# A change to a kernel

A Trainium2 kernel in raw Bass. Each change is traced through the code before it is run; then its result is given, and at the end why.

## The inputs

From the reference program:

~~~python
kernel_name = 'mk_conv_preact_d2_conv_nchw384_5fe62c'
_drawn_inputs = setup_inputs
def setup_inputs(seed: int = 0):
    np.random.seed(seed)
    _w = jnp.asarray
    def _rec_inputs():
        import jax
        import jax.numpy as jnp
        _gk = jax.random.key(seed)
        x = -0.0001836 + 1 * jax.random.normal(jax.random.fold_in(_gk, 1), (8, 384, 128, 128), jnp.float32)
        return x
    x = _rec_inputs()
    def _L0_conv_setup():
        import jax, jax.numpy as jnp
        import numpy as np
        from jax import lax
        C = 384
        key = jax.random.key(seed)
        k1, k2 = jax.random.split(key)
        x = jax.random.normal(k1, (16, C, 128, 128), dtype=jnp.float32)
        k = jax.random.normal(k2, (C, 1, 3, 3), dtype=jnp.float32)
        return {'x': x, 'k': k}
    _L0_conv_all = _L0_conv_setup()
    _L0_conv_in = {k: v for k, v in _L0_conv_all.items() if k in ('k', )}
    del _L0_conv_all
    def _L1_conv_setup():
        import jax, jax.numpy as jnp
        import numpy as np
        STRIDE = 1
        PAD = 3
        def _dwconv(x, w, stride, pad):
            C = x.shape[1]
            return jax.lax.conv_general_dilated(x, w, window_strides=(stride, stride), padding=[(pad, pad), (pad, pad)], dimension_numbers=('NCHW', 'OIHW', 'NCHW'), feature_group_count=C)
        key = jax.random.key(seed)
        k1, k2 = jax.random.split(key)
        x = jax.random.normal(k1, (16, 384, 64, 64), dtype=jnp.float32)
        k_sz = 7
        fan_out = 1 * k_sz * k_sz
        std = np.sqrt(2.0 / fan_out).astype(np.float32)
        weight = jax.random.normal(k2, (384, 1, k_sz, k_sz), dtype=jnp.float32) * std
        return {'x': x, 'weight': weight}
    _L1_conv_all = _L1_conv_setup()
    _L1_conv_in = {k: v for k, v in _L1_conv_all.items() if k in ('weight', )}
    del _L1_conv_all
    return {
        "x": x,
        "L0_conv_k": _L0_conv_in["k"],
        "L1_conv_weight": _L1_conv_in["weight"],
    }
def setup_inputs(seed=0):
    import zlib
    import numpy as np
    out = dict(_drawn_inputs(seed))
    spreads = {}
    factors = {}
    for name, (base, spread) in spreads.items():
        noise = np.random.default_rng([zlib.crc32(name.encode()), seed]).standard_normal(out[name].shape)
        drawn = base * np.exp(spread * noise) if base else spread * noise
        out[name] = jnp.asarray(drawn.astype(out[name].dtype))
    for name, factor in factors.items():
        out[name] = (out[name] * factor).astype(out[name].dtype)
    return out
~~~

## The kernel

This version passes the check below.

~~~python
from contextlib import ExitStack
import concourse.bass as bass
from concourse import mybir
F32, F16, BF16 = mybir.dt.float32, mybir.dt.float16, mybir.dt.bfloat16
ALU = mybir.AluOpType
ACT = mybir.ActivationFunctionType
AXX = mybir.AxisListType.X
P = 128
W = 128
GC = 12
NI = 4
CC = 4
CPU_ = GC // CC
RING = 4
BODY = RING * CPU_
AHEAD = 6
CONV2 = 4
K1, K2 = 3, 7
P1 = W + 4
O1 = 2
P2 = W + 4
O2 = 4
L1 = NI * P1
L2 = NI * P2 + 4
BL = 32
NB = P // BL
WIN = 42
HALO = 5
EDGE = 36
TERMS = 3
KW = TERMS * WIN
LANDED = 16 * TERMS * NB
CUT = 4
ZS, WS = 64.0, 256.0
EPS = 1e-5
Q = 32
QW = Q + K1 - 1
V1P = Q + QW - 1
V1 = V1P * K1 * 2
B1 = P * K1 * 2
R1 = QW * K1 * 2
V2P = WIN + BL - 1
V2 = V2P * K2
B2 = BL * K2
def conv_program(nc, x, k1_in, k2_in, out):
    G = x.shape[1] // GC
    HALVES = x.shape[0] // NI
    UNITS = G * HALVES
    NCH = UNITS * CPU_
    GCH = HALVES * CPU_
    assert HALVES == 2 and NCH % BODY == 0 and NCH >= 3 * BODY
    v1_all = nc.dram_tensor("v1_all", (G, GC * V1), F16, kind="Internal").ap()
    v2_all = nc.dram_tensor("v2_all", (G, 2 * GC * V2), F16, kind="Internal").ap()
    rows1 = nc.dram_tensor("rows1", (G * GC, Q, R1), F16, kind="Internal").ap()
    rows2 = nc.dram_tensor("rows2", (G, 2 * GC, WIN, B2), F16, kind="Internal").ap()
    with ExitStack() as ctx:
        def sb(name, shape, dt):
            return ctx.enter_context(nc.sbuf_tensor(name, shape, dt))
        def sem(name):
            return ctx.enter_context(nc.semaphore(name))
        X = sb("X", [P, RING, GC, NI, W], F32)
        H1 = sb("H1", [P, 2, 2, CC, L1], F16)
        H2 = sb("H2", [P, 2, 2, CC, L2], F16)
        BT = sb("BT", [P, 2, NB, CC, L2], F16)
        Z = sb("Z", [P, NI, CC * W], F32)
        DUMP = sb("DUMP", [P, 2, CC * W], BF16)
        BAND1 = sb("BAND1", [P, GC, B1], F16)
        BAND2 = sb("BAND2", [P, 2, GC, B2], F16)
        BN = sb("BN", [P, CPU_, NI, 6], F32)
        MQ1 = sb("MQ1", [P, NI, 2], F32)
        SS = sb("SS", [P, CPU_, NI, 2], F32)
        ST = sb("ST", [P, 2, NI, 2], F32)
        TMP = sb("TMP", [P, 2, 6, NI], F32)
        RB = sb("RB", [P, 2, 2, 2, NI], F32)
        SC = sb("SC", [P, 2, G], F32)
        ONES1 = sb("ONES1", [P, P], F32)
        ONES2 = sb("ONES2", [P, P], F32)
        PS = ctx.enter_context(nc.psum_tensor("PS", [P, 8, 512], F32))
        PA, PB = PS[:, 0:4, :], PS[:, 4:8, :]
        PST = PS[:, CC - 1, 0:CPU_ * 2 * NI]
        wk = X[0:G, RING - 1, :, :, :].rearrange("g b c d -> g (b c d)")
        v1_sb = wk[:, 0:GC * V1 // 2].bitcast(F16)
        at = [GC * V1 // 2]
        def work(n):
            at[0] += n
            assert at[0] <= GC * NI * W
            return wk[:, at[0] - n:at[0]]
        NW1, NW2 = GC * K1 * K1, GC * K2 * K2
        w1_sb, w1_t = work(NW1), work(NW1)
        w2_sb, rot_a, rot_b = work(NW2), work(NW2), work(NW2)
        w2_sum = work(NW2)
        mx = work(2)
        inv = work(2)
        diag = work(2 * G)
        onesg = work(P)
        bt2 = BT[0:G, :, :, :, :].rearrange("g a b c d -> g (a b c d)")
        v2_sb = bt2[:, 0:2 * GC * V2]
        taps_loaded = [sem("taps_loaded1"), sem("taps_loaded2")]
        zeroed = sem("zeroed")
        prep = [sem("prep1"), sem("prep2")]
        scales_summed = sem("scales_summed")
        vectors_stored = [sem("vectors_stored1"), sem("vectors_stored2")]
        blocks_zeroed = sem("blocks_zeroed")
        passed = sem("passed")
        x_loaded = [sem(f"x_loaded{r}") for r in range(BODY)]
        stored = [sem(f"stored{r}") for r in range(BODY)]
        gathered = [sem(f"gathered{q}") for q in range(2)]
        rows1_cut = [sem("rows1_cut_first"), sem("rows1_cut_rest")]
        rows2_cut = [sem("rows2_cut_first"), sem("rows2_cut_rest")]
        band1_loaded = [sem(f"band1_loaded{c}") for c in range(CPU_)]
        band2_loaded = [sem(f"band2_loaded{k}") for k in range(2)]
        bn_done = sem("bn_done")
        mq_ready = sem("mq_ready")
        fin = [sem("fin1"), sem("fin2")]
        summed = [sem("summed1"), sem("summed2")]
        root = [sem("root1"), sem("root2")]
        normed = [sem("normed1"), sem("normed2")]
        hi_done = [sem("hi_done1"), sem("hi_done2")]
        lo_done = [sem("lo_done1"), sem("lo_done2")]
        conv1_done, conv2_done = sem("conv1_done"), sem("conv2_done")
        y_done = sem("y_done")
        squared = sem("squared")
        out_done = sem("out_done")
        PREP = (3 + 3 + 2 * K1 + 1, 3 * (K2 + 1) + 3 + 3 + 2 * K2 + 1)
        FIN = 10
        def ring(n):
            return (n // CPU_) % RING
        def xs(n, img):
            c = n % CPU_
            return X[:, ring(n), c * CC:(c + 1) * CC, img, :]
        def flat32(tile):
            dims = " ".join("abcdef"[:len(tile.shape) - 1])
            return tile.rearrange(f"p {dims} -> p ({dims})").bitcast(F32)
        def part(H, n, which, img, off, pitch):
            return H[:, n % 2, which, :, off + img * pitch:off + img * pitch + W]
        def banks2(n):
            return PA if n in (NCH - CONV2, NCH - CONV2 + 2) else PB
        def walk(eng, slot):
            for t in range(-5, BODY):
                slot(t, lambda n: n)
            with eng.Fori(1, NCH // BODY - 1) as i:
                for t in range(BODY):
                    slot(t + BODY, lambda n: n - BODY + i * BODY)
            for t in range(NCH - BODY, NCH + 6):
                slot(t, lambda n: n)
        def wait_apart(eng, semaphore, value):
            eng.wait_ge(semaphore, value)
            if not isinstance(value, int):
                eng.sem_inc(passed, 1)
        def real(n):
            return 0 <= n < NCH
        block = ctx.enter_context(nc.Block())
        @block.sync
        def _(sp):
            sp.dma_start(w1_sb, k1_in.rearrange("(g c) o i j -> g (c o i j)", c=GC)).then_inc(taps_loaded[0], 16)
            sp.dma_start(w2_sb, k2_in.rearrange("(g c) o i j -> g (c o i j)", c=GC)).then_inc(taps_loaded[1], 16)
            def cut1(g0, g1):
                sp.dma_start(rows1[g0 * GC:g1 * GC],
                             bass.AP(v1_all.tensor, g0 * GC * V1 + (Q - 1) * 2 * K1,
                                     [[V1, (g1 - g0) * GC], [-2 * K1, Q], [1, R1]])).then_inc(rows1_cut[g0 > 0], 16)
            def cut2(g0, g1):
                sp.dma_start(rows2[g0:g1].rearrange("g c r k -> (g c) r k"),
                             bass.AP(v2_all.tensor, g0 * 2 * GC * V2 + (WIN - 1) * K2,
                                     [[V2, (g1 - g0) * 2 * GC], [-K2, WIN], [1, B2]])).then_inc(rows2_cut[g0 > 0], 16)
            def window(b):
                top = b * BL - HALO
                lo_row, hi_row = (0, EDGE) if b == 0 else (P - EDGE, P) if b == NB - 1 else (top, top + WIN)
                return lo_row, hi_row, lo_row - top
            def gather(n, k):
                q, which = n % 2, (0, 1, 0)[k]
                for b in (0, 2, 1, 3):
                    lo_row, hi_row, r0 = window(b)
                    first = TERMS * r0 + k
                    sp.dma_start(BT[first:first + TERMS * (hi_row - lo_row - 1) + 1:TERMS, q, b, :, :],
                                 H2[lo_row:hi_row, q, which, :, :]).then_inc(gathered[q], 16)
            def load(n, at):
                c, half = n % CPU_, (n // CPU_) % HALVES
                ch0 = (at(n - n % GCH) // GCH) * GC + c * CC
                for img in range(NI):
                    src = x[half * NI + img, bass.ds(ch0, CC), :, :].rearrange("c h w -> h c w")
                    sp.dma_start(xs(n, img), src).then_inc(x_loaded[n % BODY], 16)
            def slot(t, at):
                n = t + 2
                if real(n) and n % GCH < CPU_:
                    c = n % CPU_
                    g = at(n - c) // GCH
                    if n >= GCH:
                        if n == GCH:
                            sp.wait_ge(rows1_cut[1], 16)
                        wait_apart(sp, conv1_done, at(n) - CPU_ + 1)
                    elif n == 0:
                        sp.wait_ge(rows1_cut[0], 16)
                        sp.wait_ge(zeroed, 8)
                    for q in range(P // Q):
                        m0, m1 = max(q * Q - 1, 0), min((q + 1) * Q + 1, P)
                        k0 = (m0 - (q * Q - 1)) * 2 * K1
                        sp.dma_start(BAND1[q * Q:(q + 1) * Q, c * CC:(c + 1) * CC, m0 * 2 * K1:m1 * 2 * K1],
                                     rows1[bass.ds(g * GC + c * CC, CC), :, k0:k0 + (m1 - m0) * 2 * K1]
                                     .rearrange("c r k -> r c k")).then_inc(band1_loaded[c], 16)
                n = t
                if real(n) and n % GCH == 0:
                    g = at(n) // GCH
                    half = (n // GCH) % 2
                    if n == 0:
                        sp.wait_ge(prep[1], PREP[1])
                        sp.dma_start(v2_all, v2_sb).then_inc(vectors_stored[1], 16)
                        sp.wait_ge(vectors_stored[1], 16)
                        cut2(0, CUT)
                        sp.wait_ge(rows2_cut[0], 16)
                    elif n >= 2 * GCH:
                        if n == 2 * GCH:
                            sp.wait_ge(rows2_cut[1], (G // CUT - 1) * 16)
                        wait_apart(sp, conv2_done, at(n) - GCH)
                    for k, which in enumerate((0, 0, 1)):
                        sp.dma_start(BAND2[k:KW:TERMS, half, :, :],
                                     rows2[bass.ds(g, 1), which * GC:(which + 1) * GC, :, :]
                                     .rearrange("g c r k -> r (g c) k")).then_inc(band2_loaded[half], 16)
                if 0 < t < G // CUT:
                    cut2(t * CUT, (t + 1) * CUT)
                n = t + AHEAD
                if real(n) and n >= AHEAD - 3:
                    if n // CPU_ == RING - 1:
                        sp.wait_ge(vectors_stored[0], 16)
                        sp.wait_ge(vectors_stored[1], 16)
                        sp.wait_ge(scales_summed, 2)
                    if n >= BODY:
                        wait_apart(sp, stored[n % BODY], (at(n - n % BODY) // BODY) * (16 * NI))
                    load(n, at)
                n = t - 3
                if real(n):
                    if n < 2:
                        sp.wait_ge(blocks_zeroed, 1)
                    else:
                        wait_apart(sp, conv2_done, at(n) - 1)
                    wait_apart(sp, hi_done[1], NI * at(n) + NI)
                    gather(n, 0)
                    gather(n, 2)
                    wait_apart(sp, lo_done[1], NI * at(n) + NI)
                    gather(n, 1)
            for n in range(AHEAD - 3):
                load(n, lambda m: m)
            sp.wait_ge(prep[0], PREP[0])
            sp.dma_start(v1_all, v1_sb).then_inc(vectors_stored[0], 16)
            sp.wait_ge(vectors_stored[0], 16)
            cut1(0, 1)
            cut1(1, G)
            walk(sp, slot)
            for place in range(BODY):
                sp.wait_ge(stored[place], NCH // BODY * 16 * NI)
        @block.vector
        def _(dve):
            v = nc.vector
            done = [0, 0]
            w1v = w1_t.rearrange("g (c i j) -> g c i j", c=GC, i=K1)
            sq = lambda a: a.rearrange("g (c i j) -> g c i j", c=GC, i=K2)
            v1v = v1_sb.rearrange("g (c p j s) -> g c p j s", c=GC, p=V1P, j=K1)
            v2v = v2_sb.rearrange("g (s c p j) -> g s c p j", s=2, c=GC, p=V2P)
            def step(layer, ins):
                done[layer] += 1
                ins.then_inc(prep[layer], 1)
            def settle(layer):
                dve.wait_ge(prep[layer], done[layer])
            def add_rotations():
                prev = w2_sb
                for turn in range(3):
                    rot = (rot_a, rot_b, rot_a)[turn]
                    for i in range(K2):
                        step(1, v.tensor_copy(sq(rot)[:, :, i, :], sq(prev)[:, :, :, K2 - 1 - i]))
                    settle(1)
                    step(1, v.tensor_tensor(w2_sum, w2_sb if turn == 0 else w2_sum, rot, ALU.add))
                    settle(1)
                    prev = rot
            def prepare(layer):
                w, t, wt = ((w1_sb, w1_t, w1_t), (w2_sum, rot_b, rot_b))[layer]
                m, r = mx[:, layer:layer + 1], inv[:, layer:layer + 1]
                step(layer, v.tensor_scalar(t, w, -1.0, None, ALU.mult))
                settle(layer)
                step(layer, v.tensor_tensor(t, t, w, ALU.max))
                settle(layer)
                step(layer, v.reduce_max(m, t, AXX))
                settle(layer)
                step(layer, v.tensor_scalar(m, m, 1e-30, None, ALU.max))
                settle(layer)
                step(layer, v.reciprocal(r, m))
                settle(layer)
                step(layer, v.tensor_scalar(wt, w, r, WS, ALU.mult, ALU.mult))
                d = diag[:, layer * G:(layer + 1) * G]
                dve.wait_ge(zeroed, 4)
                step(layer, v.tensor_scalar(d, d, m, None, ALU.mult))
                settle(layer)
                if layer == 0:
                    rows = [(v1v[:, :, Q + 1 - dy, :, 0], v1v[:, :, Q + 1 - dy, :, 1], w1v[:, :, dy, :])
                            for dy in range(K1)]
                else:
                    rows = [(v2v[:, 0, :, WIN - K1 - dy, :], v2v[:, 1, :, WIN - K1 - dy, :], sq(wt)[:, :, dy, :])
                            for dy in range(K2)]
                    dve.wait_ge(zeroed, 11)
                for hi, lo, taps in rows:
                    step(layer, v.tensor_copy(hi, taps))
                settle(layer)
                for hi, lo, taps in rows:
                    step(layer, v.tensor_tensor(lo, taps, hi, ALU.subtract))
                assert done[layer] == PREP[layer]
            def take_scales(layer):
                dve.wait_ge(scales_summed, layer + 1)
                step(layer, v.tensor_scalar(SC[:, layer, :], PS[:, 7, layer * G:(layer + 1) * G],
                                            (1.0, 0.25)[layer] / (ZS * WS), None, ALU.mult))
                settle(layer)
            dve.wait_ge(taps_loaded[0], 16)
            prepare(0)
            take_scales(0)
            def finish(layer, u0, u):
                f, tmp, rb = fin[layer], TMP[:, layer], RB[:, layer, u0 % 2]
                mean, msq = ST[:, layer, :, 0], ST[:, layer, :, 1]
                steps = [0]
                def nxt(ins, wait=True):
                    steps[0] += 1
                    ins.then_inc(f, 1)
                    if wait:
                        dve.wait_ge(f, u * FIN + steps[0])
                dve.wait_ge(summed[layer], u + 1)
                if layer == 0:
                    nxt(v.tensor_copy(ST[:, 0, :, :], PST[:, 0:2 * NI].rearrange("p (i s) -> p i s", s=2)))
                else:
                    nxt(v.tensor_reduce(ST[:, 1, :, :], PST.rearrange("p (c i s) -> p i s c", c=CPU_, s=2), AXX,
                                        ALU.add))
                nxt(v.tensor_tensor(tmp[:, 0], mean, mean, ALU.mult))
                nxt(v.tensor_tensor(tmp[:, 1], msq, tmp[:, 0], ALU.subtract))
                nxt(v.tensor_scalar(tmp[:, 2], tmp[:, 1], 0.0, EPS, ALU.max, ALU.add))
                dve.wait_ge(root[layer], u + 1)
                nxt(v.reciprocal(tmp[:, 4], tmp[:, 3]))
                nxt(v.tensor_tensor(tmp[:, 0], tmp[:, 2], tmp[:, 4], ALU.mult))
                nxt(v.tensor_tensor(tmp[:, 1], tmp[:, 0], tmp[:, 4], ALU.mult))
                nxt(v.tensor_scalar(tmp[:, 5], tmp[:, 1], -0.5, 1.5, ALU.mult, ALU.add))
                nxt(v.scalar_tensor_tensor(rb[:, 0], tmp[:, 4], ZS, tmp[:, 5], ALU.mult, ALU.mult))
                nxt(v.scalar_tensor_tensor(rb[:, 1], mean, -1.0, rb[:, 0], ALU.mult, ALU.mult))
                assert steps[0] == FIN
            def add_conv2(n, at):
                if real(n):
                    c = n % CPU_
                    g = at(n - n % GCH) // GCH
                    dve.wait_ge(conv2_done, at(n) + 1)
                    y = X[:, ring(n), c * CC:(c + 1) * CC, :, :].rearrange("p c i w -> p (c i w)")
                    v.scalar_tensor_tensor(y, banks2(n).rearrange("p b w -> p (b w)"),
                                           SC[:, 1, bass.ds(g, 1)], y, ALU.mult, ALU.add).then_inc(out_done, 1)
            def slot(t, at):
                n = t - 3
                if real(n) and n % CPU_ == 0:
                    finish(1, n // CPU_, at(n) // CPU_)
                n = t + 1
                if real(n) and n % CPU_ == 0:
                    finish(0, n // CPU_, at(n) // CPU_)
                if t == 1:
                    take_scales(1)
                if t <= NCH:
                    add_conv2(t - 5, at)
                n = t - 3
                if real(n):
                    for img in range(NI):
                        m = NI * at(n) + img
                        dve.wait_ge(normed[1], m + 1)
                        dve.wait_ge(hi_done[1], m + 1)
                        v.tensor_tensor(part(H2, n, 1, img, O2, P2),
                                        Z[:, img, :].rearrange("p (c w) -> p c w", c=CC),
                                        part(H2, n, 0, img, O2, P2), ALU.subtract).then_inc(lo_done[1], 1)
                n = t + 4
                if real(n):
                    c = n % CPU_
                    dve.wait_ge(x_loaded[n % BODY], (at(n - n % BODY) // BODY + 1) * (16 * NI))
                    for img in range(NI):
                        v.bn_stats(BN[:, c, img, :], xs(n, img)).then_inc(bn_done, 1)
                    if c == CPU_ - 1:
                        wait_apart(dve, bn_done, NI * at(n) + NI)
                        u = at(n - c) // CPU_
                        for img in range(NI):
                            v.bn_aggr(MQ1[:, img, :], BN[:, :, img, :]).then_inc(mq_ready, 1)
                        dve.wait_ge(mq_ready, u * (NI + 2) + NI)
                        v.tensor_tensor(TMP[:, 0, 0], MQ1[:, :, 0], MQ1[:, :, 0], ALU.mult).then_inc(mq_ready, 1)
                        dve.wait_ge(mq_ready, u * (NI + 2) + NI + 1)
                        v.tensor_tensor(MQ1[:, :, 1], MQ1[:, :, 1], TMP[:, 0, 0], ALU.add).then_inc(mq_ready, 1)
                n = t
                if real(n):
                    c = n % CPU_
                    g = at(n - n % GCH) // GCH
                    dve.wait_ge(conv1_done, at(n) + 1)
                    for img in range(NI):
                        v.scalar_tensor_tensor(xs(n, img), PA[:, :, img * W:(img + 1) * W],
                                               SC[:, 0, bass.ds(g, 1)], xs(n, img), ALU.mult, ALU.add,
                                               accum_out=SS[:, c, img, 0:1]).then_inc(y_done, 1)
                if t > NCH:
                    add_conv2(t - 5, at)
                if t == -1:
                    dve.wait_ge(taps_loaded[1], 16)
                    add_rotations()
                if t == 0:
                    prepare(1)
            walk(dve, slot)
        @block.scalar
        def _(act):
            def normalise2(n, at):
                m = NI * at(n)
                rb = RB[:, 1, (n // CPU_) % 2]
                for img in range(NI):
                    if real(n + 3):
                        act.wait_ge(lo_done[0], m + 3 * NI + img + 1)
                    else:
                        act.wait_ge(lo_done[1], m - NI + img + 1)
                    nc.scalar.activation(Z[:, img, :].rearrange("p (c w) -> p c w", c=CC), xs(n, img),
                                         ACT.Identity, bias=rb[:, 1, img:img + 1],
                                         scale=rb[:, 0, img:img + 1]).then_inc(normed[1], 1)
            def normalise1(n, img, at):
                m = NI * at(n)
                rb = RB[:, 0, (n // CPU_) % 2]
                if img == 0:
                    if n == 0:
                        act.wait_ge(zeroed, 9)
                    if n >= 2:
                        wait_apart(act, conv1_done, at(n) - 1)
                if real(n - 4):
                    act.wait_ge(lo_done[1], m - 4 * NI + img + 1)
                elif n > 0:
                    act.wait_ge(lo_done[0], m - NI + img + 1)
                nc.scalar.activation(part(H1, n, 0, img, O1, P1), xs(n, img), ACT.Identity,
                                     bias=rb[:, 1, img:img + 1],
                                     scale=rb[:, 0, img:img + 1]).then_inc(hi_done[0], 1)
                nc.scalar.activation(Z[:, img, :].rearrange("p (c w) -> p c w", c=CC), xs(n, img),
                                     ACT.Identity, bias=rb[:, 1, img:img + 1],
                                     scale=rb[:, 0, img:img + 1]).then_inc(normed[0], 1)
            def store(n, img, at):
                c, half = n % CPU_, (n // CPU_) % HALVES
                ch0 = (at(n - n % GCH) // GCH) * GC + c * CC
                if img == 0:
                    wait_apart(act, out_done, at(n) + 1)
                dst = out[half * NI + img, bass.ds(ch0, CC), :, :].rearrange("c h w -> h c w")
                act.dma_start(dst, xs(n, img)).then_inc(stored[n % BODY], 16)
            def take_root(layer, u):
                act.wait_ge(fin[layer], u * FIN + 4)
                nc.scalar.activation(TMP[:, layer, 3], TMP[:, layer, 2], ACT.Sqrt).then_inc(root[layer], 1)
            def square(n, at):
                for img in range(NI):
                    act.wait_ge(y_done, NI * at(n) + img + 1)
                    if n > 0 or img >= 2:
                        act.wait_ge(squared, NI * at(n) + img - 1)
                    nc.scalar.activation(DUMP[:, img % 2].rearrange("p (c w) -> p c w", c=CC), xs(n, img), ACT.Square,
                                         accum_out=SS[:, n % CPU_, img, 1:2]).then_inc(squared, 1)
            def slot(t, at):
                n = t - 3
                if real(n) and n % CPU_ == 0:
                    take_root(1, at(n) // CPU_)
                n = t + 1
                if real(n) and n % CPU_ == 0:
                    take_root(0, at(n) // CPU_)
                n = t - 3
                if real(n):
                    if n % CPU_ == 0:
                        act.wait_ge(fin[1], (at(n) // CPU_) * FIN + FIN)
                    normalise2(n, at)
                n = t + 1
                if real(n) and n % CPU_ == 0:
                    act.wait_ge(fin[0], (at(n) // CPU_) * FIN + FIN)
                for img in range(NI):
                    if real(t + 1):
                        normalise1(t + 1, img, at)
                    if real(t - 5):
                        store(t - 5, img, at)
                if real(t):
                    square(t, at)
            walk(act, slot)
        @block.gpsimd
        def _(pool):
            g = nc.gpsimd
            g.memset(v1_sb.bitcast(F32), 0.0).then_inc(zeroed, 1)
            g.memset(diag, 0.0).then_inc(zeroed, 1)
            pool.wait_ge(zeroed, 2)
            for k in range(2):
                d = diag[:, k * G:(k + 1) * G]
                g.affine_select(out=d, in_=d, compare_op=ALU.not_equal, fill=1.0, base=0, pattern=[[-1, G]],
                                channel_multiplier=1).then_inc(zeroed, 1)
            g.memset(onesg, 1.0).then_inc(zeroed, 1)
            g.memset(ONES1[:], 1.0 / P).then_inc(zeroed, 1)
            g.memset(ONES2[:], 1.0 / (GC * P * W)).then_inc(zeroed, 1)
            for whole in (BAND1[:], H1[:]):
                g.memset(flat32(whole), 0.0).then_inc(zeroed, 1)
            for whole in (H2[:], v2_sb):
                g.memset(flat32(whole), 0.0).then_inc(zeroed, 1)
            pool.wait_ge(zeroed, 11)
            def high_parts2(n, at):
                u = at(n - n % CPU_) // CPU_
                wait_apart(pool, fin[1], u * FIN + FIN)
                if n >= 2:
                    wait_apart(pool, gathered[n % 2], ((at(n) - n % 2) // 2) * LANDED)
                rb = RB[:, 1, (n // CPU_) % 2]
                for img in range(NI):
                    g.tensor_scalar(part(H2, n, 0, img, O2, P2), xs(n, img), rb[:, 0, img:img + 1],
                                    rb[:, 1, img:img + 1], ALU.mult, ALU.add).then_inc(hi_done[1], 1)
            def low_parts1(n, at):
                for img in range(NI):
                    wait_apart(pool, normed[0], NI * at(n) + img + 1)
                    wait_apart(pool, hi_done[0], NI * at(n) + img + 1)
                    g.tensor_tensor(part(H1, n, 1, img, O1, P1), Z[:, img, :].rearrange("p (c w) -> p c w", c=CC),
                                    part(H1, n, 0, img, O1, P1), ALU.subtract).then_inc(lo_done[0], 1)
            def slot(t, at):
                if real(t - 3):
                    high_parts2(t - 3, at)
                if real(t + 1):
                    low_parts1(t + 1, at)
                if t == 1:
                    pool.wait_ge(vectors_stored[1], 16)
                    g.memset(flat32(BT[:]), 0.0).then_inc(blocks_zeroed, 1)
            walk(pool, slot)
        @block.tensor
        def _(pe):
            mm = nc.tensor.matmul
            def spread_scales(layer):
                pe.wait_ge(prep[layer], PREP[layer])
                at = slice(layer * G, (layer + 1) * G)
                mm(PS[:, 7, at], onesg, diag[:, at], start=True, stop=True).then_inc(scales_summed, 1)
                pe.wait_ge(prep[layer], PREP[layer] + 1)
            pe.wait_ge(zeroed, 7)
            spread_scales(0)
            def sums(t, at):
                u = t - 2
                if real(u) and u % CPU_ == 0:
                    pe.wait_ge(squared, NI * at(u) + NI * CPU_)
                    pe.wait_ge(y_done, NI * at(u) + NI * CPU_)
                    mm(PST, ONES2[:], SS[:].rearrange("p c i s -> p (c i s)"), start=True,
                       stop=True).then_inc(summed[1], 1)
                u = t + 2
                if real(u) and u % CPU_ == 0:
                    pe.wait_ge(mq_ready, (at(u) // CPU_ + 1) * (NI + 2))
                    if real(t):
                        pe.wait_ge(y_done, NI * at(t) + NI)
                    mm(PST[:, 0:2 * NI], ONES1[:], MQ1[:].rearrange("p i s -> p (i s)"), start=True,
                       stop=True).then_inc(summed[0], 1)
            def copied(t, at):
                if real(t - 3) and (t - 3) % CPU_ == 0:
                    pe.wait_ge(fin[1], (at(t - 3) // CPU_) * FIN + 1)
                if real(t + 1) and (t + 1) % CPU_ == 0:
                    pe.wait_ge(fin[0], (at(t + 1) // CPU_) * FIN + 1)
            def slot(t, at):
                n = t
                for ch in range(CC):
                    if not real(n):
                        continue
                    c = n % CPU_
                    if ch == 0:
                        pe.wait_ge(band1_loaded[c], (at(n - n % GCH) // GCH) * 64 + 64)
                        pe.wait_ge(lo_done[0], NI * at(n) + NI)
                        if n >= 1:
                            pe.wait_ge(y_done, NI * at(n))
                    if ch == CC - 1:
                        copied(t, at)
                    band = BAND1[:, c * CC + ch, :].rearrange("p (m j s) -> p j s m", m=P, j=K1)
                    k = 0
                    for j in range(K1):
                        for which, ws in ((0, 0), (1, 0), (0, 1)):
                            data = H1[:, n % 2, which, ch, :].rearrange("p (i q) -> p i q", i=NI)
                            last = mm(PA[:, ch, :], band[:, j, ws, :], data[:, :, O1 - 1 + j:O1 - 1 + j + W],
                                      start=k == 0, stop=k == 3 * K1 - 1)
                            k += 1
                    if ch == CC - 1:
                        last.then_inc(conv1_done, 1)
                if t == 1:
                    spread_scales(1)
                n = t - 4
                if real(n):
                    c = n % CPU_
                    half = (n // GCH) % 2
                    pe.wait_ge(band2_loaded[half], (at(n - n % BODY) // BODY + 1) * (16 * TERMS))
                    pe.wait_ge(gathered[n % 2], ((at(n) - n % 2) // 2 + 1) * LANDED)
                    if n == NCH - CONV2:
                        pe.wait_ge(y_done, NI * NCH)
                    elif n > NCH - CONV2:
                        pe.wait_ge(out_done, n - 1)
                    elif n >= 1:
                        pe.wait_ge(out_done, at(n))
                    for ch in range(CC):
                        if ch == CC - 1 and n == NCH - CONV2:
                            copied(t, at)
                        band = BAND2[0:KW, half, c * CC + ch, :].rearrange("p (m j) -> p j m", m=BL)
                        for j in range(K2):
                            for b in range(NB):
                                rows = BT[0:KW, n % 2, b, ch, O2 - K2 // 2 + j:]
                                rows = bass.AP(rows.tensor, rows.offset, [rows.ap[0], [P2, NI], [1, W]])
                                last = mm(banks2(n)[b * BL:(b + 1) * BL, ch, :], band[:, j, :],
                                          rows, start=j == 0, stop=j == K2 - 1, tile_position=(0, b * BL))
                    last.then_inc(conv2_done, 1)
                sums(t, at)
            walk(pe, slot)
def kernel(**inputs):
    import numpy as _np
    import concourse.bacc as _bacc
    from concourse import mybir as _mybir
    from concourse.bass_utils import run_bass_kernel_spmd as _run
    nc = _bacc.Bacc("TRN2", target_bir_lowering=False, num_devices=1)
    arrays, args = {}, []
    for name in ("x", "L0_conv_k", "L1_conv_weight"):
        a = _np.ascontiguousarray(inputs[name])
        arrays[f"in_{name}"] = a
        args.append(nc.dram_tensor(f"in_{name}", a.shape, _mybir.dt.from_np(a.dtype), kind="ExternalInput").ap())
    shape = tuple(inputs["x"].shape)
    args.append(nc.dram_tensor("out_y", shape, _mybir.dt.float32, kind="ExternalOutput").ap())
    conv_program(nc, *args)
    r = _run(nc, [arrays], core_ids=[0])
    return r.results[0]["out_y"]
~~~

## The check

Each version is built for the chip and then run in the instruction-level simulator with its race detector on. The run must end, and the outputs must be finite and agree with the reference within bounds. A version can fail by a data race, a semaphore race, a deadlock, NaN or inf, wrong values, a read of memory that it has not written, or a refusal by the build. The simulator fills memory that was never written with NaN and refuses most reads of bytes that still belong to an earlier tile. The race detector takes semaphore waits and drains, with what follows from them, as order. Queue order serves between TensorE's matmuls and transposes, except in the row-tile case below; on another engine it does not order a compute instruction's write after an earlier compute instruction's read, whatever the distance. It also counts as data races, when nothing orders them, two engines on one PSUM bank and 32-partition quadrant, reads included; two matmuls from different row tiles of one tiling mode into one bank and quadrant; and two Pool instructions in which different Q7 cores both read or both write the same 16 partitions, the cores being counted from each operand's start partition. A wait on an engine's compute instruction covers its earlier compute instructions. Most reads of SBUF or PSUM bytes last written under another tensor's name are refused, padding included.

## Change 1, to the kernel above

~~~diff
--- before.py
+++ after.py
@@ -26,10 +26,10 @@
 NB = P // BL
 WIN = 42
 HALO = 5
-EDGE = 36
 TERMS = 3
 KW = TERMS * WIN
-LANDED = 16 * TERMS * NB
+LANDED = 16 * TERMS
+ROWS = P + 2 * HALO
 CUT = 4
 ZS, WS = 64.0, 256.0
 EPS = 1e-5
@@ -53,6 +53,7 @@
     v2_all = nc.dram_tensor("v2_all", (G, 2 * GC * V2), F16, kind="Internal").ap()
     rows1 = nc.dram_tensor("rows1", (G * GC, Q, R1), F16, kind="Internal").ap()
     rows2 = nc.dram_tensor("rows2", (G, 2 * GC, WIN, B2), F16, kind="Internal").ap()
+    staged = nc.dram_tensor("staged", (2, 2, ROWS, CC * L2), F16, kind="Internal").ap()
     with ExitStack() as ctx:
         def sb(name, shape, dt):
             return ctx.enter_context(nc.sbuf_tensor(name, shape, dt))
@@ -100,10 +101,12 @@
         prep = [sem("prep1"), sem("prep2")]
         scales_summed = sem("scales_summed")
         vectors_stored = [sem("vectors_stored1"), sem("vectors_stored2")]
-        blocks_zeroed = sem("blocks_zeroed")
         passed = sem("passed")
         x_loaded = [sem(f"x_loaded{r}") for r in range(BODY)]
         stored = [sem(f"stored{r}") for r in range(BODY)]
+        high_staged = [sem(f"high_staged{q}") for q in range(2)]
+        low_staged = [sem(f"low_staged{q}") for q in range(2)]
+        halo_zeroed = sem("halo_zeroed")
         gathered = [sem(f"gathered{q}") for q in range(2)]
         rows1_cut = [sem("rows1_cut_first"), sem("rows1_cut_rest")]
         rows2_cut = [sem("rows2_cut_first"), sem("rows2_cut_rest")]
@@ -162,17 +165,16 @@
                 sp.dma_start(rows2[g0:g1].rearrange("g c r k -> (g c) r k"),
                              bass.AP(v2_all.tensor, g0 * 2 * GC * V2 + (WIN - 1) * K2,
                                      [[V2, (g1 - g0) * 2 * GC], [-K2, WIN], [1, B2]])).then_inc(rows2_cut[g0 > 0], 16)
-            def window(b):
-                top = b * BL - HALO
-                lo_row, hi_row = (0, EDGE) if b == 0 else (P - EDGE, P) if b == NB - 1 else (top, top + WIN)
-                return lo_row, hi_row, lo_row - top
+            def stage(n, which, done):
+                q = n % 2
+                sp.dma_start(staged[q, which, HALO:HALO + P, :],
+                             H2[:, q, which, :, :].rearrange("p c l -> p (c l)")).then_inc(done[q], 16)
             def gather(n, k):
                 q, which = n % 2, (0, 1, 0)[k]
-                for b in (0, 2, 1, 3):
-                    lo_row, hi_row, r0 = window(b)
-                    first = TERMS * r0 + k
-                    sp.dma_start(BT[first:first + TERMS * (hi_row - lo_row - 1) + 1:TERMS, q, b, :, :],
-                                 H2[lo_row:hi_row, q, which, :, :]).then_inc(gathered[q], 16)
+                rows = staged[q, which, 0:WIN, :]
+                rows = bass.AP(rows.tensor, rows.offset, [[CC * L2, WIN], [BL * CC * L2, NB], [1, CC * L2]])
+                sp.dma_start(BT[k:KW:TERMS, q, :, :, :].rearrange("p b c l -> p b (c l)"),
+                             rows).then_inc(gathered[q], 16)
             def load(n, at):
                 c, half = n % CPU_, (n // CPU_) % HALVES
                 ch0 = (at(n - n % GCH) // GCH) * GC + c * CC
@@ -228,14 +230,21 @@
                     load(n, at)
                 n = t - 3
                 if real(n):
-                    if n < 2:
-                        sp.wait_ge(blocks_zeroed, 1)
+                    q, turn = n % 2, (at(n) - n % 2) // 2
+                    if n >= 2:
+                        wait_apart(sp, gathered[q], turn * LANDED)
                     else:
+                        sp.wait_ge(halo_zeroed, 64)
+                    wait_apart(sp, hi_done[1], NI * at(n) + NI)
+                    stage(n, 0, high_staged)
+                    wait_apart(sp, lo_done[1], NI * at(n) + NI)
+                    stage(n, 1, low_staged)
+                    if n >= 2:
                         wait_apart(sp, conv2_done, at(n) - 1)
-                    wait_apart(sp, hi_done[1], NI * at(n) + NI)
+                    wait_apart(sp, high_staged[q], turn * 16 + 16)
                     gather(n, 0)
                     gather(n, 2)
-                    wait_apart(sp, lo_done[1], NI * at(n) + NI)
+                    wait_apart(sp, low_staged[q], turn * 16 + 16)
                     gather(n, 1)
             for n in range(AHEAD - 3):
                 load(n, lambda m: m)
@@ -244,6 +253,12 @@
             sp.wait_ge(vectors_stored[0], 16)
             cut1(0, 1)
             cut1(1, G)
+            sp.wait_ge(zeroed, 10)
+            for rows in (slice(0, HALO), slice(HALO + P, ROWS)):
+                for q in range(2):
+                    sp.dma_start(staged[q, :, rows, :].rearrange("s r l -> r s l"),
+                                 H2[0:HALO].rearrange("p a s c l -> p (a s c l)")[:, 0:2 * CC * L2]
+                                 .rearrange("p (s l) -> p s l", s=2)).then_inc(halo_zeroed, 16)
             walk(sp, slot)
             for place in range(BODY):
                 sp.wait_ge(stored[place], NCH // BODY * 16 * NI)
@@ -488,7 +503,10 @@
                 u = at(n - n % CPU_) // CPU_
                 wait_apart(pool, fin[1], u * FIN + FIN)
                 if n >= 2:
-                    wait_apart(pool, gathered[n % 2], ((at(n) - n % 2) // 2) * LANDED)
+                    wait_apart(pool, high_staged[n % 2], ((at(n) - n % 2) // 2) * 16)
+                    wait_apart(pool, low_staged[n % 2], ((at(n) - n % 2) // 2) * 16)
+                if n == 0:
+                    pool.wait_ge(halo_zeroed, 64)
                 rb = RB[:, 1, (n // CPU_) % 2]
                 for img in range(NI):
                     g.tensor_scalar(part(H2, n, 0, img, O2, P2), xs(n, img), rb[:, 0, img:img + 1],
@@ -504,9 +522,6 @@
                     high_parts2(t - 3, at)
                 if real(t + 1):
                     low_parts1(t + 1, at)
-                if t == 1:
-                    pool.wait_ge(vectors_stored[1], 16)
-                    g.memset(flat32(BT[:]), 0.0).then_inc(blocks_zeroed, 1)
             walk(pool, slot)
         @block.tensor
         def _(pe):
~~~

### Trace

**Step 1. Hunks in order.**
- Constants: `EDGE` goes, `LANDED` becomes 16*3 = 48, `ROWS` = 128 + 10 = 138.
- New DRAM tensor `staged`, (2, 2, 138, CC*L2 = 2128) F16.
- Semaphores: `blocks_zeroed` out; `high_staged[2]`, `low_staged[2]`, `halo_zeroed` in.
- `window` out; `stage` copies an H2 half to DRAM; `gather` becomes one DMA per term, reading overlapping windows from `staged`.
- SP slot: new order of waits, stages and gathers.
- SP prologue: wait `zeroed` 10, four halo DMAs.
- Pool `high_parts2`: waits on the stages in place of `gathered`; wait on `halo_zeroed` at n = 0.
- Pool `slot`: the BT memset and its `vectors_stored[1]` wait go.

**Step 2. Are the addresses of `gather` in bounds and the right rows?** The source is `[[CC * L2, WIN], [BL * CC * L2, NB], [1, CC * L2]]` from row 0 of `staged[q, which]`. The last row is 41 + 3*32 = 137, inside 138. Row r of block b is staged row 32b + r, and staged row 5 holds image row 0, so it is image row 32b + r - 5, matching the old `top = b * BL - HALO`. The destination `BT[k:KW:TERMS, ...]` has 42 partitions for each k (0..123, 1..124, 2..125), by 4, by 2128. `p b c l -> p b (c l)` is contiguous. The partition moves in dim 0 alone, as the Trainium skill's DMA page requires of an SBUF side. Shapes agree, and the term order (hi, lo, hi) is unchanged.

**Step 3. Is every byte PE reads in BT written, now that the memset is gone?** PE reads `BT[0:KW, ...]`, 126 partitions. The three gathers write all 126, all four blocks, all 2128 columns for parity q. Partitions 126 and 127 are never read. The furthest column is 1 + 6 + 3*132 + 127 = 530, below L2 = 532. Nothing is left unwritten.

**Step 4. Is all of `staged` written before a gather?** Rows 5..132 come from `stage`. Rows 0..4 and 133..137 come from the prologue loop: two row slices times two q, each `staged[q, :, rows, :]` covering both halves; 5 x 2 x 2128 on each side. The source is `H2[0:HALO]` flattened, columns 0..4255, which is q = 0 with both halves. It must hold zeros. `zeroed` counts: v1 1, diag 2, two selects 4, onesg 5, ONES1 6, ONES2 7, BAND1 8, H1 9, H2 10, v2 11. So `sp.wait_ge(zeroed, 10)` is met by the H2 memset. Four DMAs give 64, and `sp.wait_ge(halo_zeroed, 64)` stands before the stages of n = 0 and 1, hence before every gather. The wait asks for the whole total, so partial counts cannot mislead it.

**Step 5. Can H2 be written while a halo DMA reads it?** The first H2 write is Pool's `high_parts2(0)`, after `pool.wait_ge(halo_zeroed, 64)`. DVE's low part of n = 0 waits `hi_done[1]` ≥ 1, which follows that Pool wait. The pair is ordered. Pool's memsets wait on nothing from SP, so the new prologue wait cannot form a cycle.

**Step 6. First trips of the SP block.** n = 0 (t = 3): turn 0; `halo_zeroed` 64, `hi_done[1]` 4, stage hi; `lo_done[1]` 4, stage lo; `high_staged[0]` 16, gathers 0 and 2; `low_staged[0]` 16, gather 1. `gathered[0]` reaches 48, and PE's wait for n = 0 is 1*48. n = 1 does the same on parity 1. n = 2: turn 1, `gathered[0]` ≥ 48 before `staged[0]` is overwritten; `conv2_done` ≥ 1 before BT parity 0 is overwritten, which is conv2 of n = 0; `high_staged[0]` ≥ 32. The Trainium skill says on its DMA page that the same queue does not order a DMA after an earlier one it depends on; here each write-then-read and read-then-write on `staged` has a full-count wait between.

**Step 7. Middle and last trips.** In the loop with i = 2, slot t = 13 has n = 10, `at(n)` = 22, turn = 11: `gathered[0]` ≥ 528, which is eleven earlier gathers (0, 2, ..., 20) at 48. BODY = 12 is even, so parity holds between n and `at(n)`. The last, n = 191: turn 95, `gathered[1]` ≥ 4560, PE waits 4608 = 96*48. Totals agree.

**Step 8. Do Pool's weaker waits leave H2 exposed?** At n, Pool rewrites H2 hi of parity q. The old readers are the stage DMA of n - 2 and DVE's subtract of n - 2. `high_staged` ≥ turn*16 covers the first. The second is covered by `low_staged` ≥ turn*16, because that DMA was issued after `lo_done[1]`. DVE's low write of n must follow the low stage of n - 2: DVE waits `hi_done[1]` of n, and Pool had waited `low_staged`. Closed through Pool.

**Step 9. Could a different increment meet one of these waits?** When Pool waits for `high_staged[q]` = 16*turn, the stage of n cannot have been issued, since it needs `hi_done[1]` of n, which Pool raises later. The low stage is later still. On SP, the stage of n + 2 follows SP's own waits on n. For `gathered`, the gather of n + 2 waits `conv2_done` ≥ n + 1, so PE has passed its wait for n. The three gathers of one n share a semaphore, but only the total of 48 is asked for. No mixed meeting.

**Step 10. What did the removed memset order?** `v2_sb` is a view of BT and is stored to `v2_all` at t = 0; `sp.wait_ge(vectors_stored[1], 16)` follows on SP itself, before the gather at t = 3. Earlier Pool and DVE writes of `v2_sb` precede `prep[1]`, which SP also waited for. The view has BT's own name.

**Step 11. Does a cycle appear?** SP at slot t now waits for `lo_done[1]` of n = t - 3 before gathering. That needs Pool's high parts of n, ACT's `normed[1]` and DVE, none of which needs the gather of n. Pool's stage waits concern n - 2, issued two SP slots earlier. The `conv2_done` wait keeps its value. Nothing is circular.

**Step 12. X and RB reuse.** Pool's reads of X for n still precede conv2 of n, since SP issues its gathers after `hi_done[1]`; `out_done`, the store and the reload follow. DVE waits `hi_done[1]` itself before RB comes round again. Neither relied on Pool's old `gathered` wait. Semaphores grow by four net, and SBUF does not grow.

**Step 13. Weighing.** No fault was found. The riskiest new access is the overlapping read of `staged` against the next stage of the same parity, closed by `wait_apart(sp, gathered[q], turn * LANDED)`; next is the lost BT zeroing, closed by the halo rows being gathered into all 126 partitions. The data is copied unchanged, so the values should stay the same. The forecast is a pass, with a small remainder for the builder's treatment of the new access patterns.

Verdict before the run: it passes the check (chance of passing: 90 in 100).

### Result

The version passed the check. It also gave the right result on a Trainium2 chip.

## Why change 1 passed

A near version failed with a data race:

~~~text
RaceCondition: Single-core race (core 0)
WRITE(H1) without proper synchronization with prior op READ(H1) that updates halo_zeroed to 64, but this WRITE only waited on halo_zeroed >= 0. The prior op is SDMA packets on HWDGE queue of SP (qSPDynamicHW) engines 0,1,2,3,4 (#20 on engine 0).
Prior Instruction I-75 :  SP DMACopy out=[dt.float16@staged_set+870352:[[2128, 5], [293664, 2], [1, 2128]]] in=[dt.float16@H1_set:[[8448, 5], [2128, 2], [1, 2128]]] queue=qSPDynamicHW mode=Copy oob_is_err=True cce_op=AluOpType.bypass single_packet=False ant_dge_precooked=True  update:S[halo_zeroed]+=16
[cut]
~~~

From that version to this one:

~~~diff
--- before.py
+++ after.py
@@ -254,9 +254,9 @@
             cut1(0, 1)
             cut1(1, G)
-            sp.wait_ge(zeroed, 9)
+            sp.wait_ge(zeroed, 10)
             for rows in (slice(0, HALO), slice(HALO + P, ROWS)):
                 for q in range(2):
                     sp.dma_start(staged[q, :, rows, :].rearrange("s r l -> r s l"),
-                                 H1[0:HALO].rearrange("p a s c l -> p (a s c l)")[:, 0:2 * CC * L2]
+                                 H2[0:HALO].rearrange("p a s c l -> p (a s c l)")[:, 0:2 * CC * L2]
                                  .rearrange("p (s l) -> p s l", s=2)).then_inc(halo_zeroed, 16)
             walk(sp, slot)
@@ -506,4 +506,6 @@
                     wait_apart(pool, high_staged[n % 2], ((at(n) - n % 2) // 2) * 16)
                     wait_apart(pool, low_staged[n % 2], ((at(n) - n % 2) // 2) * 16)
+                if n == 0:
+                    pool.wait_ge(halo_zeroed, 64)
                 rb = RB[:, 1, (n // CPU_) % 2]
                 for img in range(NI):
~~~

The easiest place to break is the source of the halo zeros. Four SP DMAs fill the ten border rows of `staged` from `H2[0:HALO]`, columns 0 to 4255. That is exactly parity 0 of H2 (2 * 4 * 532 = 4256), whose high half Pool overwrites at n = 0. `if n == 0: pool.wait_ge(halo_zeroed, 64)` holds that write until all four DMAs have posted 16. DVE's low part of n = 0 follows through `hi_done[1]`.

The near version read `H1` instead and had no such Pool wait. Its message says a WRITE(H1) "only waited on halo_zeroed >= 0", against a DMA that brings the semaphore to 64. Offset 870352 is q = 1, row 133, so the reader is the last of the four. The writer is not named; likely it is ACT's first `normalise1`, which waits for `zeroed` 9 and for none of the halo DMAs. Both versions wait for a Pool memset before reading the zeros, so what was missing was order between the read and the later write.

The message gives the rule: a compute instruction's write needs a wait that covers an earlier SP DMA read of the same bytes. The Trainium skill's DMA page adds that only the full count means the transfer is done. H2 without the Pool wait was not run.

The trace in hindsight. The forecast was right. Step 5 decided it: it names the halo read of H2, its first overwriter and `pool.wait_ge(halo_zeroed, 64)`, the pair whose counterpart on H1 raced. Steps 4, 6 and 7 recount correctly (`zeroed` 10, 64, 528, 4560, 4608).

Step 13 is false in "closed by the halo rows being gathered into all 126 partitions". Halo rows reach 5 * 3 = 15 partitions in block 0 and 15 in block 3, and none in blocks 1 and 2. All 42 staged rows times three terms fill the 126, as step 3 says.

The result settles the doubt left about the builder's treatment of the overlapping source pattern, on the simulator and on the chip.

To carry over. When a DMA borrows a zeroed working buffer as its source of zeros, check that the buffer's first later writer waits for that DMA's full count, as well as that the DMA waits for the zeroing.
